# A change to a kernel

A Trainium2 kernel in Tile for eight cores. Each change is traced through the code before it is run; then its result is given, and at the end why.

## The inputs

From the reference program:

~~~python
kernel_name = 'mk_adaln_ffn_d2_seqx_r8_6ee376'
~~~

The reference program's inputs, by name, type and shape, before any split over the cores:

~~~text
x: bfloat16 [32, 128, 128]
fside_BxS_0: bfloat16 [32, 128]
cond_1024: bfloat16 [32, 128]
L0_cond_coeffs: bfloat16 [3, 3, 3]
L0_ffn_Wg: bfloat16 [128, 8]
L0_ffn_bg: bfloat16 [8]
L0_ffn_W1: bfloat16 [8, 128, 256]
L0_ffn_b1: bfloat16 [8, 256]
L0_ffn_W2: bfloat16 [8, 256, 128]
L0_ffn_b2: bfloat16 [8, 128]
L1_cond_Wx: bfloat16 [128, 128]
L1_cond_Wh: bfloat16 [128, 128]
L1_cond_b: bfloat16 [128]
L1_ffn_ln_scale: bfloat16 [128]
L1_ffn_ln_bias: bfloat16 [128]
L1_ffn_gate_w: bfloat16 [8, 128]
L1_ffn_Wg: bfloat16 [8, 128, 256]
L1_ffn_Wu: bfloat16 [8, 128, 256]
L1_ffn_Wd: bfloat16 [8, 256, 128]
L1_ffn_sWg: bfloat16 [128, 256]
L1_ffn_sWu: bfloat16 [128, 256]
L1_ffn_sWd: bfloat16 [256, 128]
~~~

## The kernel

This version passes the check below.

~~~python
import numpy as np
import ml_dtypes
from concourse import mybir
F32 = mybir.dt.float32
BF = mybir.dt.bfloat16
FP16 = mybir.dt.float16
AF = mybir.ActivationFunctionType
OP = mybir.AluOpType
AX = mybir.AxisListType
E = 8
D = 128
NB = 32
W = 2 * NB
FIRST = 3
SWEEPS = 7
def input_shard_spec():
    b = ("core_a", "core_b", "hbm")
    return {
        "x": (b, None, None),
        "fside_BxS_0": (b, None),
        "cond_1024": (b, None),
    }
def _bc(ap, n):
    return ap.unsqueeze(len(ap.shape)).to_broadcast(list(ap.shape) + [n])
def _top2_gates(nc, pool, pre, lg, inv_t, eps, gt):
    v = nc.vector
    t3 = lambda n: pool.tile([128, 2, E], F32, name=pre + n)
    t2 = lambda n: pool.tile([128, 2], F32, name=pre + n)
    z, s2, rd = t2("z"), t2("s2"), t2("rd")
    mx, d, th, sel, den, ex, es = (t3(n) for n in "mx d th sel den ex es".split())
    for r in range(2):
        v.max(out=mx[:, r, :], in_=lg[:, r, :])
    yield
    v.tensor_tensor(d[:], lg, _bc(mx[:, :, 0], E), OP.subtract)
    nc.scalar.activation(th[:], d[:], AF.Tanh, scale=0.5 * inv_t)
    yield
    v.tensor_tensor(sel[:], lg, _bc(mx[:, :, 1], E), OP.is_ge)
    yield
    v.tensor_scalar(den[:], th[:], -1.0, 1.0, OP.mult, OP.add)
    yield
    v.reciprocal(den[:], den[:])
    yield
    v.scalar_tensor_tensor(ex[:], th[:], 1.0, den[:], OP.add, OP.mult)
    yield
    v.tensor_tensor(es[:], ex[:], sel[:], OP.mult)
    yield
    v.tensor_reduce(z[:], ex[:], AX.X, OP.add)
    v.tensor_reduce(s2[:], es[:], AX.X, OP.add)
    yield
    v.scalar_tensor_tensor(rd[:], z[:], float(eps), s2[:], OP.mult, OP.add)
    yield
    v.reciprocal(rd[:], rd[:])
    yield
    v.tensor_tensor(gt, es[:], _bc(rd[:], E), OP.mult)
    yield
def kernel(tc, ins, outs):
    nc = tc.nc
    out = outs[0]
    v, s, pe, g = nc.vector, nc.scalar, nc.tensor, nc.gpsimd
    const_np = np.zeros((128, 140), np.float32)
    const_np[:, :128] = np.eye(128)
    for n in range(4):
        for a in range(3):
            for b in range(3):
                r = n * 9 + a * 3 + b
                const_np[r, 128:132] = (a >= 1, a == 0, a == 2, a != 2)
                const_np[r, 132:136] = (b >= 1, b == 0, b == 2, b != 2)
                const_np[r, 136 + n] = 1
    const_d = nc.inline_tensor(const_np.astype(ml_dtypes.bfloat16), "constbf")
    with tc.sbuf_pool(name="const", bufs=1) as cp, tc.sbuf_pool(name="work", bufs=1) as wp, \
            tc.sbuf_pool(name="rot", bufs=3) as rp, tc.psum_pool(name="ps", bufs=1) as pp:
        def A(shape=(128, 512), dt=F32, name="pA"):
            return pp.tile(list(shape), dt, name=name, tag="A", bufs=5)
        f, c = ins["fside_BxS_0"], ins["cond_1024"]
        FC = [cp.tile([36, 128], BF, name=f"FC{i}") for i in range(2)]
        nc.sync.dma_start(out=FC[1][:], in_=c[:, :].unsqueeze(1).to_broadcast([4, 9, 128]))
        CT = cp.tile([128, 140], BF, name="CT")
        nc.scalar.dma_start(out=CT[:], in_=const_d[:])
        nc.sync.dma_start(out=FC[0][:], in_=f[:, :].unsqueeze(1).to_broadcast([4, 9, 128]))
        I = CT[:, 0:128]
        mk = CT[0:36, 128:140]
        cf = cp.tile([36, 3], BF, name="cf")
        nc.gpsimd.dma_start(
            out=cf[:], in_=ins["L0_cond_coeffs"][:, :, :].rearrange("a b c -> (a b) c").unsqueeze(0).to_broadcast([4, 9, 3])
        )
        X = []
        for h in range(2):
            xt = cp.tile([128, 2, D], BF, name=f"X{h}")
            nc.scalar.dma_start(
                out=xt[:], in_=ins["x"][2 * h:2 * h + 2, :, :].flatten().rearrange("(p r d) -> p r d", p=128, r=2)
            )
            X.append(xt)
        s.preload_act_table(AF.Gelu)
        W1 = cp.tile([128, E, 256], BF, name="W1")
        W2 = cp.tile([128, E, 2, D], BF, name="W2")
        w1v = ins["L0_ffn_W1"][:, :, :].rearrange("e d h -> d e h")
        w2v = ins["L0_ffn_W2"][:, :, :].rearrange("e (p c) d -> p e c d", c=2)
        b1r = cp.tile([8, 256], BF, name="b1r")
        b2r = cp.tile([8, D], BF, name="b2r")
        nc.sync.dma_start(out=b1r[:], in_=ins["L0_ffn_b1"][:, :])
        nc.sync.dma_start(out=W1[:, 0:4, :], in_=w1v[:, 0:4, :])
        nc.sync.dma_start(out=W2[:, 0:4], in_=w2v[:, 0:4])
        nc.sync.dma_start(out=W1[:, 4:8, :], in_=w1v[:, 4:8, :])
        nc.sync.dma_start(out=W2[:, 4:8], in_=w2v[:, 4:8])
        nc.sync.dma_start(out=b2r[:], in_=ins["L0_ffn_b2"][:, :])
        Wg0 = cp.tile([128, E], BF, name="Wg0")
        nc.gpsimd.dma_start(out=Wg0[:], in_=ins["L0_ffn_Wg"][:, :])
        dz = cp.tile([128, 512], BF, name="dz")
        v.memset(dz[:], 0.0)
        bgp = cp.tile([128, 2, E], BF, name="bgp")
        v.memset(bgp[:], 0.0)
        nc.gpsimd.dma_start(out=bgp[0:1, :, :], in_=ins["L0_ffn_bg"][:].unsqueeze(0).to_broadcast([2, E]).unsqueeze(0))
        Wx = cp.tile([128, 128], BF, name="Wx")
        Wh = cp.tile([128, 128], BF, name="Wh")
        nc.sync.dma_start(out=Wx[:], in_=ins["L1_cond_Wx"][:, :])
        nc.sync.dma_start(out=Wh[:], in_=ins["L1_cond_Wh"][:, :])
        bpad = cp.tile([128, 128], BF, name="bpad")
        v.memset(bpad[:], 0.0)
        nc.gpsimd.dma_start(out=bpad[0:1, :], in_=ins["L1_cond_b"][:].unsqueeze(0))
        hc4 = cp.tile([4, 128], BF, name="hc4")
        nc.gpsimd.dma_start(out=hc4[:], in_=c[:, :])
        Wg = cp.tile([128, 9, 256], BF, name="Wg")
        Wu = cp.tile([128, 9, 256], BF, name="Wu")
        Wd = cp.tile([128, 9, 2, D], BF, name="Wd")
        gwr = cp.tile([8, 128], BF, name="gwr")
        nc.gpsimd.dma_start(out=gwr[:], in_=ins["L1_ffn_gate_w"][:, :])
        lnr = cp.tile([2, 128], BF, name="lnr")
        nc.gpsimd.dma_start(out=lnr[0:1, :], in_=ins["L1_ffn_ln_scale"][:].unsqueeze(0))
        nc.gpsimd.dma_start(out=lnr[1:2, :], in_=ins["L1_ffn_ln_bias"][:].unsqueeze(0))
        nc.gpsimd.dma_start(out=Wg[:, 8, :], in_=ins["L1_ffn_sWg"][:, :])
        nc.gpsimd.dma_start(out=Wu[:, 8, :], in_=ins["L1_ffn_sWu"][:, :])
        nc.gpsimd.dma_start(out=Wd[:, 8], in_=ins["L1_ffn_sWd"][:, :].rearrange("(p c) d -> p c d", c=2))
        nc.gpsimd.dma_start(out=Wg[:, 0:8, :], in_=ins["L1_ffn_Wg"][:, :, :].rearrange("e d h -> d e h"))
        nc.gpsimd.dma_start(out=Wu[:, 0:8, :], in_=ins["L1_ffn_Wu"][:, :, :].rearrange("e d h -> d e h"))
        nc.gpsimd.dma_start(out=Wd[:, 0:8], in_=ins["L1_ffn_Wd"][:, :, :].rearrange("e (p c) d -> p e c d", c=2))
        e0 = cp.tile([128, 128], BF, name="e0")
        v.memset(e0[:], 0.0)
        v.memset(e0[0:1, :], 1.0)
        ones16 = cp.tile([128, 256], BF, name="ones16")
        v.memset(ones16[:], 1.0)
        one1 = cp.tile([128, 1], FP16, name="one1")
        v.memset(one1[:], 1.0)
        mh = cp.tile([128, 2], F32, name="mh")
        g.memset(mh[:], -0.5)
        m128 = cp.tile([128, 128], F32, name="m128")
        g.memset(m128[:], 1.0 / 128)
        F36 = cp.tile([36, 3, 128], BF, name="F36")
        G36 = cp.tile([36, 2, 256], BF, name="G36")
        b1T = cp.tile([128, 2, 8], F32, name="b1T")
        h0T = cp.tile([128, 4], FP16, name="h0T")
        class Half:
            pass
        a, b = Half(), Half()
        for h, z in enumerate((a, b)):
            z.h = h
            z.xT = cp.tile([128, 256], BF, name=f"xT{h}")
            z.dW = cp.tile([128, 256], BF, name=f"dW{h}")
            z.gt0 = cp.tile([128, 2, E], F32, name=f"gtA{h}")
            z.gt1 = cp.tile([128, 2, E], F32, name=f"gtB{h}")
            z.yT = cp.tile([128, 256], BF, name=f"yT{h}")
            z.xp = cp.tile([128, 256], FP16, name=f"xp{h}")
            z.H = cp.tile([128, 256], FP16, name=f"H{h}")
            z.ends = [cp.tile([128, 2, NB + 1], FP16, name=f"end{h}{i}") for i in range(2)]
            z.mine = cp.tile([128, 2, D], BF, name=f"mine{h}")
            z.pend = []
        y1 = [wp.tile([36, 128], BF, name=f"y1{i}") for i in range(2)]
        y2 = [wp.tile([36, 128], BF, name=f"y2{i}") for i in range(2)]
        def warm(n):
            wz = A(name="wz")
            for _ in range(n):
                pe.matmul(wz[:], dz[:, 0:128], dz[:], start=True, stop=True)
        def powers():
            for i in (1, 0):
                v.tensor_scalar(y1[i][:], FC[i][:], mk[:, 4 * i:4 * i + 1], mk[:, 4 * i + 1:4 * i + 2], OP.mult, OP.add)
                v.tensor_scalar(y2[i][:], FC[i][:], mk[:, 4 * i + 2:4 * i + 3], mk[:, 4 * i + 3:4 * i + 4], OP.mult, OP.add)
                if i == 1:
                    gtab(0)
                    gtab(1)
            for i in (2, 1, 0):
                v.scalar_tensor_tensor(F36[:, i, :], y1[0][:], cf[:, i:i + 1], y2[0][:], OP.mult, OP.mult)
        def gtab(n):
            gv = G36[:, n // 2].rearrange("p (c n q) -> p n c q", c=2, n=2)[:, n % 2]
            v.scalar_tensor_tensor(gv, y1[1][:].rearrange("p (q c) -> p c q", c=2), mk[:, 8 + n:9 + n],
                                   y2[1][:].rearrange("p (q c) -> p c q", c=2), OP.mult, OP.mult)
        def transp(z):
            wps = A((128, 256), BF, name="wps")
            for r in range(2):
                pe.transpose(wps[:, r * 128:(r + 1) * 128], X[z.h][:, r, :], I)
            s.copy(z.xT[:], wps[:])
        def cond(z):
            h = z.h
            P01 = A((128, 2, 256), name="P01")
            P2 = A((128, 256), name="P2")
            for i in (2, 1, 0):
                pe.matmul(P2[:] if i == 2 else P01[:, i, :], F36[:, i, :], G36[:, h, :], start=True, stop=True)
            yield
            ta = wp.tile([128, 256], F32, name=f"ta{h}")
            v.tensor_tensor(ta[:], z.xT[:], P2[:], OP.mult)
            yield
            v.tensor_tensor(ta[:], ta[:], P01[:, 1, :], OP.add)
            yield
            v.tensor_tensor(ta[:], ta[:], z.xT[:], OP.mult)
            yield
            v.tensor_tensor(z.dW[:], ta[:], P01[:, 0, :], OP.add)
            yield
        def router0(z):
            h = z.h
            lp = A((128, 2, E), name="lp")
            pe.matmul(lp[:].rearrange("p r e -> p (r e)"), e0[:], bgp[:].rearrange("p r e -> p (r e)"), start=True,
                      stop=False, skip_group_check=True)
            for r in range(2):
                pe.matmul(lp[:, r, :], z.dW[:, r * 128:(r + 1) * 128], Wg0[:], start=False, stop=r == 1,
                          skip_group_check=True)
            lg = wp.tile([128, 2, E], F32, name=f"lg{h}")
            v.tensor_copy(lg[:], lp[:])
            yield
            yield from _top2_gates(nc, wp, f"a{h}", lg[:], 1.0 / 5.0, 1e-9, z.gt0[:])
            z.gb = wp.tile([128, 2, E], BF, name=f"gb0{h}")
            v.tensor_copy(z.gb[:], z.gt0[:])
            yield
        def gates_t(z):
            gTp = A((8, 256), name="gTp")
            for r in range(2):
                pe.matmul(gTp[:, r * 128:(r + 1) * 128], z.gb[:, r, :], I, start=True, stop=True)
            z.gT = wp.tile([8, 256], BF, name=f"gT{z.h}")
            v.tensor_copy(z.gT[:], gTp[:])
        def up0(z, e):
            z.u = A((128, 2, 256), name="u")
            z.hh = rp.tile([128, 2, 256], BF, name="h0", tag="h0")
            for cc in range(2):
                pe.matmul(z.u[:, cc, :], W1[:, e, cc::2], z.dW[:], start=True, stop=True)
        def gelu0(z, e, cc):
            s.activation(z.hh[:, cc, :], z.u[:, cc, :], AF.Gelu, bias=b1T[:, cc, e:e + 1])
        def down0(z, e, hh):
            if e % 2 == 0:
                z.oe = A((128, 2, 2, D), name="oe")
            for r in range(2):
                for cc in range(2):
                    pe.matmul(z.oe[:, e % 2, r, :], hh[:, cc, r * 128:(r + 1) * 128], W2[:, e, cc, :],
                              start=cc == 0, stop=cc == 1)
        def prod0(z, e):
            z.pr = rp.tile([128, 2, 2, D], BF, name="pr", tag="pr")
            gv_ = z.gt0[:, :, e:e + 2].rearrange("p r e -> p e r")
            v.tensor_tensor(z.pr[:], z.oe[:], _bc(gv_, D), OP.mult)
        def accum0(z, pr, e):
            for k in range(2):
                for r in range(2):
                    pe.matmul(z.yp[:, r * 128:(r + 1) * 128], pr[:, k, r, :], I, start=e + k + r == 0, stop=False,
                              skip_group_check=True)
        def experts0(z):
            prev = None
            pend = None
            for e in range(E + 1):
                if e == 0:
                    z.yp = pp.tile([128, 256], F32, name="yp", tag="acc", bufs=1)
                if e < E:
                    up0(z, e)
                    hh = z.hh
                    gelu0(z, e, 0)
                    yield
                    gelu0(z, e, 1)
                if e:
                    down0(z, e - 1, prev)
                    if e == 6:
                        gates_t(z)
                    if e % 2 == 0:
                        if pend is not None:
                            accum0(z, pend, e - 4)
                        prod0(z, e - 2)
                        pend = z.pr
                prev = hh
                yield
            pe.matmul(z.yp[:], b2r[:], z.gT[:], start=False, stop=False, skip_group_check=True)
            xp = A((128, 256), name="xp")
            pe.matmul(xp[:], Wx[:], z.xT[:], start=True, stop=False)
            pe.matmul(xp[:], bpad[:], ones16[:], start=False, stop=False)
            accum0(z, pend, 6)
            v.tensor_copy(z.yT[:], z.yp[:])
            yield
            pe.matmul(xp[:], Wx[:], z.yT[:], start=False, stop=True)
            v.tensor_scalar(z.xp[:], xp[:], 60000.0, -60000.0, OP.min, OP.max)
            yield
        def cls(ap, k):
            return ap.rearrange("p (c n q ch) -> p c ch n q", c=2, n=2, ch=2)[:, k % 2, k // 2]
        def rnn(z):
            for i in range(2):
                g.tensor_copy(z.ends[i][:, :, 0:1], h0T[:, 2 * z.h:2 * z.h + 2].unsqueeze(2))
            prev = None
            for w in range(SWEEPS):
                ps = pp.tile([128, 8, 2, NB], F32, name="step", tag="r", bufs=2)
                k0 = FIRST if w == 0 else 0
                xv = z.xp[:].rearrange("p (c n q ch) -> p ch c n q", c=2, n=2, ch=2)
                for ch in range(k0 // 2, 2):
                    kk = max(k0, 2 * ch)
                    pe.matmul(ps[:, kk:2 * ch + 2], I, xv[:, ch, kk - 2 * ch:], start=ch == k0 // 2, stop=False,
                              skip_group_check=True)
                if w:
                    prev = z.ends[(w + 1) % 2][:, :, 0:NB]
                for k in range(k0, 4):
                    if prev is not None:
                        pe.matmul(ps[:, k], Wh[:], prev, start=False, stop=True, skip_group_check=True)
                    if w == SWEEPS - 1:
                        dst = cls(z.H[:], k)
                    elif k == 3:
                        dst = z.ends[w % 2][:, :, 1:1 + NB]
                    else:
                        st = rp.tile([128, 2, NB], FP16, name="st", tag=f"st{z.h}")
                        dst = st[:]
                    s.activation(dst, ps[:, k], AF.Tanh)
                    prev = dst
                    yield
        def consts1():
            gwp = A((128, 8), name="gwp")
            pe.matmul(gwp[:], gwr[:], I[0:8, 0:8], start=True, stop=True)
            lnp = A((128, 2), name="lnp")
            pe.matmul(lnp[:], lnr[:], I[0:2, 0:2], start=True, stop=True)
            gw = cp.tile([128, 8], F32, name="gw")
            v.tensor_copy(gw[:], gwp[:])
            ln = cp.tile([128, 2], F32, name="ln")
            v.tensor_copy(ln[:], lnp[:])
            gs = cp.tile([128, 8], F32, name="gs")
            v.tensor_scalar(gs[:], gw[:], ln[:, 0:1], None, OP.mult)
            lnb = cp.tile([128, 128], F32, name="lnb")
            v.tensor_copy(lnb[:], ln[:, 1:2].to_broadcast([128, 128]))
            yield
            mean_p = A((128, 8), name="mean_p")
            pe.matmul(mean_p[:], m128[:], gs[:], start=True, stop=True)
            cb_p = A((128, 8), name="cb_p")
            pe.matmul(cb_p[:], lnb[:], gw[:], start=True, stop=True)
            gc = cp.tile([128, 8], F32, name="gc")
            v.tensor_tensor(gc[:], gs[:], mean_p[:], OP.subtract)
            v.tensor_copy(Rt[:, 0:8], gc[:])
            v.tensor_tensor(Rt[:, 9:17], gc[:], Rt[:, 0:8], OP.subtract)
            v.memset(Rt[:, 8:9], 1.0)
            v.tensor_copy(cb[:], cb_p[:])
            yield
        Rt = cp.tile([128, 17], BF, name="Rt")
        cb = cp.tile([128, 8], F32, name="cb")
        def router1(z):
            h = z.h
            hsq = wp.tile([128, 256], FP16, name=f"hsq{h}")
            v.tensor_tensor(hsq[:], z.H[:], z.H[:], OP.mult)
            rl = A((128, 2, 10), name="rl")
            for r in range(2):
                cs = slice(r * 128, (r + 1) * 128)
                pe.matmul(rl[:, r, 0:9], z.H[:, cs], Rt[:, 0:9], start=r == 0, stop=False, skip_group_check=True)
                pe.matmul(rl[:, r, 0:8], z.H[:, cs], Rt[:, 9:17], start=False, stop=False, skip_group_check=True)
                pe.matmul(rl[:, r, 9:10], hsq[:, cs], one1[:], start=False, stop=r == 1, skip_group_check=True)
            yield
            rs = wp.tile([128, 2, 10], F32, name=f"rs{h}")
            v.tensor_copy(rs[:], rl[:])
            mu2 = wp.tile([128, 2], F32, name=f"mu2{h}")
            v.scalar_tensor_tensor(mu2[:], rs[:, :, 8], -1.0 / 16384, rs[:, :, 8], OP.mult, OP.mult)
            var = wp.tile([128, 2], F32, name=f"var{h}")
            v.scalar_tensor_tensor(var[:], rs[:, :, 9], 1.0 / 128, mu2[:], OP.mult, OP.add)
            v.tensor_scalar(var[:], var[:], 0.0, 1e-5, OP.max, OP.add)
            rstd = wp.tile([128, 2], F32, name=f"rstd{h}")
            g.tensor_tensor(rstd[:], var[:], mh[:], OP.pow)
            yield
            lg = wp.tile([128, 2, E], F32, name=f"lgb{h}")
            v.tensor_tensor(lg[:], rs[:, :, 0:8], _bc(rstd[:], E), OP.mult)
            v.tensor_tensor(lg[:], lg[:], cb[:].unsqueeze(1).to_broadcast([128, 2, E]), OP.add)
            yield
            yield from _top2_gates(nc, wp, f"b{h}", lg[:], 1.0, 1e-5, z.gt1[:])
        ORDER = [8] + list(range(8))
        def gu1(z, e):
            z.gp, z.up = A((128, 2, 256), name="gp"), A((128, 2, 256), name="up")
            for cc in range(2):
                pe.matmul(z.gp[:, cc, :], Wg[:, e, cc::2], z.H[:], start=True, stop=True)
            for cc in range(2):
                pe.matmul(z.up[:, cc, :], Wu[:, e, cc::2], z.H[:], start=True, stop=True)
        def experts1(z, rt):
            nxt = lambda n: [next(rt, None) for _ in range(n)]
            accf = z.acc[:].rearrange("p r d -> p (r d)")
            oe, pend, ts = None, None, {}
            def accum(pend, last):
                for k in range(2):
                    pe.matmul(accf, I, pend[:, k].rearrange("p r d -> p (r d)"), start=False, stop=last and k == 1,
                              skip_group_check=True)
            for i in range(len(ORDER) + 1):
                if i < len(ORDER):
                    e = ORDER[i]
                    gp, up = z.gp, z.up
                    sg = rp.tile([128, 2, 256], BF, name="sg", tag="sg")
                    ts[i] = rp.tile([128, 2, 256], BF, name="t1", tag="t1")
                    s.activation(sg[:], gp[:], AF.Silu)
                    if i + 1 < len(ORDER):
                        gu1(z, ORDER[i + 1])
                    nxt((1, 1, 3, 3)[i] if i < 4 else 0)
                    yield
                    v.tensor_tensor(ts[i][:], sg[:], up[:], OP.mult)
                    nxt((1, 1, 3, 9)[i] if i < 4 else 0)
                if i:
                    e, t = ORDER[i - 1], ts.pop(i - 1)
                    if e == 8:
                        for r in range(2):
                            for cc in range(2):
                                pe.matmul(z.acc[:, r, :], t[:, cc, r * 128:(r + 1) * 128], Wd[:, e, cc, :],
                                          start=False, stop=False, skip_group_check=True)
                    else:
                        if e % 2 == 0:
                            oe = A((128, 2, 2, D), name="oe1")
                        for r in range(2):
                            for cc in range(2):
                                pe.matmul(oe[:, e % 2, r, :], t[:, cc, r * 128:(r + 1) * 128], Wd[:, e, cc, :],
                                          start=cc == 0, stop=cc == 1)
                        if e % 2 == 1:
                            if pend is not None:
                                accum(pend, False)
                            pend = rp.tile([128, 2, 2, D], BF, name="pr1", tag="pr")
                            gv_ = z.gt1[:, :, e - 1:e + 1].rearrange("p r e -> p e r")
                            v.tensor_tensor(pend[:], oe[:], _bc(gv_, D), OP.mult)
                    yield
            accum(pend, True)
            v.tensor_tensor(z.mine[:], z.acc[:], X[z.h][:], OP.add)
            yield
        def start1(z, rt):
            z.acc = pp.tile([128, 2, D], F32, name="acc", tag="acc", bufs=1)
            gu1(z, 8)
            next(rt)
            for r in range(2):
                pe.matmul(z.acc[:, r, :], z.yT[:, r * 128:(r + 1) * 128], I, start=r == 0, stop=False, skip_group_check=True)
        def ship(z):
            h = z.h
            every = cp.tile([128, 8, 256], BF, name=f"every{h}")
            with tc.collective(replica_groups=[list(range(8))], shared_outs=[every[:]], sems=1) as cc_:
                (recv,) = cc_.sems
                cc_.remote_dma_broadcast_einops(every[:], z.mine[:].rearrange("p r d -> p (r d)"), remote_sem=recv,
                                                repeat="R p f -> S p R f")
                cc_.wait_inc(recv, 16, acquire=[every[:]])
            ov = out[:, :, :].rearrange("(R h n) t d -> h R (n t d)", R=8, h=2)[h].rearrange("R (p f) -> p R f", p=128)
            nc.sync.dma_start(out=ov, in_=every[:])
        def step(gen, n=1):
            ok = True
            for _ in range(n):
                ok = next(gen, 0) is None
            return ok
        def drain(*gens):
            gens = list(gens)
            while gens:
                gens = [q for q in gens if step(q)]
        ET = mybir.EngineType
        with tc.manual_schedule(engines={ET.PE, ET.Activation, ET.DVE}):
            warm(8)
            b1p = A((128, 2, 8), name="b1p")
            transp(a)
            for cc in range(2):
                pe.matmul(b1p[:, cc, :], b1r[:, cc::2], I[0:8, 0:8], start=True, stop=True)
            transp(b)
            warm(2)
            powers()
            drain(cond(a))
            v.tensor_copy(b1T[:], b1p[:])
            l0a, l0b = experts0(a), experts0(b)
            rt = router0(a)
            step(l0a, 1)
            step(rt, 1)
            step(l0a, 2)
            step(rt, 4)
            gtab(2)
            step(rt, 1)
            gtab(3)
            cb_ = cond(b)
            step(cb_)
            step(l0a, 1)
            while step(rt):
                step(cb_)
            step(l0a, 2)
            drain(cb_)
            step(l0a, 4)
            h0p = A((128, 4), name="h0p")
            pe.matmul(h0p[:], hc4[:], I[0:4, 0:4], start=True, stop=True)
            v.tensor_scalar(h0T[:], h0p[:], 60000.0, -60000.0, OP.min, OP.max)
            rtb = router0(b)
            step(l0a, 7)
            step(l0b, 1)
            step(l0a, 1)
            step(l0b, 1)
            step(rtb, 1)
            drain(l0a)
            step(l0b, 1)
            ra, rb = rnn(a), rnn(b)
            while step(ra):
                step(rtb, 4)
                if not step(l0b):
                    break
            cs = consts1()
            while step(ra):
                step(rb)
                step(cs)
            rt = router1(a)
            start1(a, rt)
            l1a = experts1(a, rt)
            live = True
            while step(l1a):
                if live:
                    live = step(rb)
            drain(rb)
            ship(a)
            rt = router1(b)
            start1(b, rt)
            drain(experts1(b, rt))
            ship(b)
~~~

## The check

Each version is built for the chip and then run in the instruction-level simulator with its race detector on. The run must end, and the outputs must be finite and agree with the reference within bounds. A version can fail by a data race, a semaphore race, a deadlock, NaN or inf, wrong values, a read of memory that it has not written, or a refusal by the build. The simulator fills memory that was never written with NaN and refuses most reads of bytes that still belong to an earlier tile. Tile gives a tile its slot at its first write; tiles of one tag take their slots in the order in which the code first writes them, while other ready work may be reordered; a deadlock over slots is found when the kernel is built. The race detector takes semaphore waits and drains, with what follows from them, as order. Queue order serves between TensorE's matmuls and transposes, except in the row-tile case below; on another engine it does not order a compute instruction's write after an earlier compute instruction's read, whatever the distance. It also counts as data races, when nothing orders them, two engines on one PSUM bank and 32-partition quadrant, reads included; two matmuls from different row tiles of one tiling mode into one bank and quadrant; and two Pool instructions in which different Q7 cores both read or both write the same 16 partitions, the cores being counted from each operand's start partition. A wait on an engine's compute instruction covers its earlier compute instructions. Most reads of SBUF or PSUM bytes last written under another tensor's name are refused, padding included.

## Change 1, to the kernel above

~~~diff
--- before.py
+++ after.py
@@ -71,6 +71,7 @@
             tc.sbuf_pool(name="rot", bufs=3) as rp, tc.psum_pool(name="ps", bufs=1) as pp:
         def A(shape=(128, 512), dt=F32, name="pA"):
             return pp.tile(list(shape), dt, name=name, tag="A", bufs=5)
+        s.preload_act_table(AF.Gelu)
         f, c = ins["fside_BxS_0"], ins["cond_1024"]
         FC = [cp.tile([36, 128], BF, name=f"FC{i}") for i in range(2)]
         nc.sync.dma_start(out=FC[1][:], in_=c[:, :].unsqueeze(1).to_broadcast([4, 9, 128]))
@@ -90,7 +91,6 @@
                 out=xt[:], in_=ins["x"][2 * h:2 * h + 2, :, :].flatten().rearrange("(p r d) -> p r d", p=128, r=2)
             )
             X.append(xt)
-        s.preload_act_table(AF.Gelu)
         W1 = cp.tile([128, E, 256], BF, name="W1")
         W2 = cp.tile([128, E, 2, D], BF, name="W2")
         w1v = ins["L0_ffn_W1"][:, :, :].rearrange("e d h -> d e h")
@@ -170,12 +170,14 @@
             for _ in range(n):
                 pe.matmul(wz[:], dz[:, 0:128], dz[:], start=True, stop=True)
         def powers():
-            for i in (1, 0):
-                v.tensor_scalar(y1[i][:], FC[i][:], mk[:, 4 * i:4 * i + 1], mk[:, 4 * i + 1:4 * i + 2], OP.mult, OP.add)
-                v.tensor_scalar(y2[i][:], FC[i][:], mk[:, 4 * i + 2:4 * i + 3], mk[:, 4 * i + 3:4 * i + 4], OP.mult, OP.add)
-                if i == 1:
-                    gtab(0)
-                    gtab(1)
+            mf = wp.tile([36, 12], F32, name="mf")
+            v.tensor_copy(mf[:], mk)
+            s.activation(y1[0][:], FC[0][:], AF.Identity, scale=mf[:, 0:1], bias=mf[:, 1:2])
+            s.activation(y2[0][:], FC[0][:], AF.Identity, scale=mf[:, 2:3], bias=mf[:, 3:4])
+            v.tensor_scalar(y1[1][:], FC[1][:], mf[:, 4:5], mf[:, 5:6], OP.mult, OP.add)
+            v.tensor_scalar(y2[1][:], FC[1][:], mf[:, 6:7], mf[:, 7:8], OP.mult, OP.add)
+            gtab(0)
+            gtab(1)
             for i in (2, 1, 0):
                 v.scalar_tensor_tensor(F36[:, i, :], y1[0][:], cf[:, i:i + 1], y2[0][:], OP.mult, OP.mult)
         def gtab(n):
@@ -189,8 +191,8 @@
             s.copy(z.xT[:], wps[:])
         def cond(z):
             h = z.h
-            P01 = A((128, 2, 256), name="P01")
-            P2 = A((128, 256), name="P2")
+            P01 = pp.tile([128, 2, 256], F32, name="P01", tag="r", bufs=2)
+            P2 = A((128, 256), name="P2") if h == 0 else pp.tile([128, 512], F32, name="P2", tag="r", bufs=2)[:, 0:256]
             for i in (2, 1, 0):
                 pe.matmul(P2[:] if i == 2 else P01[:, i, :], F36[:, i, :], G36[:, h, :], start=True, stop=True)
             yield
@@ -362,7 +364,7 @@
             v.tensor_tensor(lg[:], lg[:], cb[:].unsqueeze(1).to_broadcast([128, 2, E]), OP.add)
             yield
             yield from _top2_gates(nc, wp, f"b{h}", lg[:], 1.0, 1e-5, z.gt1[:])
-        ORDER = [8] + list(range(8))
+        ORDERS = [[8] + list(range(8)), list(range(8)) + [8]]
         def gu1(z, e):
             z.gp, z.up = A((128, 2, 256), name="gp"), A((128, 2, 256), name="up")
             for cc in range(2):
@@ -372,7 +374,8 @@
         def experts1(z, rt):
             nxt = lambda n: [next(rt, None) for _ in range(n)]
             accf = z.acc[:].rearrange("p r d -> p (r d)")
-            oe, pend, ts = None, None, {}
+            oe, pend, ts, wait = None, None, {}, []
+            ORDER = ORDERS[z.h]
             def accum(pend, last):
                 for k in range(2):
                     pe.matmul(accf, I, pend[:, k].rearrange("p r d -> p (r d)"), start=False, stop=last and k == 1,
@@ -393,30 +396,38 @@
                 if i:
                     e, t = ORDER[i - 1], ts.pop(i - 1)
                     if e == 8:
+                        if pend is not None:
+                            accum(pend, False)
+                            pend = None
                         for r in range(2):
                             for cc in range(2):
                                 pe.matmul(z.acc[:, r, :], t[:, cc, r * 128:(r + 1) * 128], Wd[:, e, cc, :],
-                                          start=False, stop=False, skip_group_check=True)
+                                          start=False, stop=i == len(ORDER) and r + cc == 2, skip_group_check=True)
                     else:
                         if e % 2 == 0:
-                            oe = A((128, 2, 2, D), name="oe1")
+                            oe = A((128, 2, 2, D), name="oe1") if z.h == 0 else \
+                                pp.tile([128, 2, 2, D], F32, name="oe1", tag="r", bufs=2)
                         for r in range(2):
                             for cc in range(2):
                                 pe.matmul(oe[:, e % 2, r, :], t[:, cc, r * 128:(r + 1) * 128], Wd[:, e, cc, :],
                                           start=cc == 0, stop=cc == 1)
                         if e % 2 == 1:
-                            if pend is not None:
-                                accum(pend, False)
-                            pend = rp.tile([128, 2, 2, D], BF, name="pr1", tag="pr")
-                            gv_ = z.gt1[:, :, e - 1:e + 1].rearrange("p r e -> p e r")
-                            v.tensor_tensor(pend[:], oe[:], _bc(gv_, D), OP.mult)
+                            wait.append((e, oe))
+                    while wait and i >= 3:
+                        pe_, po = wait.pop(0)
+                        if pend is not None:
+                            accum(pend, False)
+                        pend = rp.tile([128, 2, 2, D], BF, name="pr1", tag="pr")
+                        gv_ = z.gt1[:, :, pe_ - 1:pe_ + 1].rearrange("p r e -> p e r")
+                        v.tensor_tensor(pend[:], po[:], _bc(gv_, D), OP.mult)
                     yield
-            accum(pend, True)
+            if pend is not None:
+                accum(pend, True)
             v.tensor_tensor(z.mine[:], z.acc[:], X[z.h][:], OP.add)
             yield
         def start1(z, rt):
             z.acc = pp.tile([128, 2, D], F32, name="acc", tag="acc", bufs=1)
-            gu1(z, 8)
+            gu1(z, ORDERS[z.h][0])
             next(rt)
             for r in range(2):
                 pe.matmul(z.acc[:, r, :], z.yT[:, r * 128:(r + 1) * 128], I, start=r == 0, stop=False, skip_group_check=True)
@@ -441,27 +452,30 @@
                 gens = [q for q in gens if step(q)]
         ET = mybir.EngineType
         with tc.manual_schedule(engines={ET.PE, ET.Activation, ET.DVE}):
-            warm(8)
+            warm(9)
             b1p = A((128, 2, 8), name="b1p")
             transp(a)
             for cc in range(2):
                 pe.matmul(b1p[:, cc, :], b1r[:, cc::2], I[0:8, 0:8], start=True, stop=True)
             transp(b)
-            warm(2)
             powers()
-            drain(cond(a))
+            gtab(2)
+            ca = cond(a)
+            step(ca)
+            cb_ = cond(b)
+            step(ca, 1)
+            gtab(3)
+            drain(ca)
             v.tensor_copy(b1T[:], b1p[:])
             l0a, l0b = experts0(a), experts0(b)
             rt = router0(a)
             step(l0a, 1)
             step(rt, 1)
             step(l0a, 2)
-            step(rt, 4)
-            gtab(2)
-            step(rt, 1)
-            gtab(3)
-            cb_ = cond(b)
             step(cb_)
+            step(rt, 2)
+            step(cb_, 1)
+            step(rt, 2)
             step(l0a, 1)
             while step(rt):
                 step(cb_)
~~~

### Trace

1. The hunks in order.
   - `s.preload_act_table(AF.Gelu)` moves above the first DMA.
   - `powers()` gains `mf` [36,12] fp32. `y1[0]` and `y2[0]` move to ScalarE, while `y1[1]` and `y2[1]` take their scalars from `mf`.
   - `cond`: `P01` moves from tag "A" to tag "r"; `P2` stays in "A" for a and goes to "r" for b, as a slice of a [128,512] tile.
   - `ORDERS` replaces `ORDER`; half b runs experts 0..7 and then 8.
   - `experts1` gains the `wait` list, an early `accum` before expert 8, a computed `stop`, and `oe1` in "r" for b.
   - `start1` issues `gu1(z, ORDERS[z.h][0])`.
   - In the main sequence `warm(8)` becomes `warm(9)`, `warm(2)` goes, `gtab(2)` and `gtab(3)` move up, and the `cond(b)` steps shift.

2. Preload. It reads no tile. `Gelu`, `Tanh` and `Silu` already alternate on this engine, and moving the preload changes no data. Closed.

3. `powers()` values. The old loop at i=0 used mk columns 0,1 and 2,3, and at i=1 columns 4,5 and 6,7. The new calls use `mf[:, 0:1]`, `mf[:, 1:2]`, `mf[:, 2:3]`, `mf[:, 3:4]`, then 4..7. Identity computes `scale*in + bias`, the same formula as mult then add, and the table entries 0 and 1 are exact in fp32.
   Is a per-partition scale legal on ScalarE? The Trainium skill's ScalarE page gives scale and bias as immediates or per-partition pointer operands, and lists identity among the cheap functions that every set carries. `mf` is fp32, starts at partition 0 and has 36 rows, as `FC[0]` does.
   The writer of `mf` is `v.tensor_copy(mf[:], mk)`, all 12 columns, emitted before both activations. Legal and written.

4. Can the move to ScalarE make a cycle? ScalarE order is copy `xT` a, copy `xT` b, then the two Identities. The copies wait for transposes, which are issued before `powers()`. The Identities wait for `mf` on VectorE, which waits only for the `CT` DMA. VectorE then does `y1[1]`, `y2[1]`, `gtab(0)`, `gtab(1)`, and F36, which waits for ScalarE. TensorE's next work, cond(a), waits for F36. Every edge points back in issue order, so no cycle forms.

5. G36 order. `gtab(0)` and `gtab(1)` fill `G36[:, 0]`; `gtab(2)` and `gtab(3)` fill `G36[:, 1]`. `step(ca)` reads `G36[:, 0, :]`, after `powers()`. Does anything read half 1 before `gtab(3)`? `cb_ = cond(b)` only makes the generator; its first matmul comes at `step(cb_)`, after `gtab(3)` and `drain(ca)`. Both halves are complete when read.

6. PSUM total: "A" 5, "acc" 1, "r" 2 makes 8 banks. Tag "r" now holds `step` (8*2*32*4 = 2048 B), `P01` (2*256*4 = 2048 B), the [128,512] tile (2048 B) and `oe1` (2*2*128*4 = 2048 B). All are one bank, so the total stays 8.

7. Tag "r" by first write. P01a takes slot 0; `i == 2` comes first in the loop, so P2b takes slot 1, then P01b needs slot 0. P01a's last reader is the `z.dW` add of a, emitted in `drain(ca)` before `step(cb_)`. The matmul therefore waits on work already ahead of it.
   The next tile is the first `step` of rnn(a). P2b's reader is the first `ta` multiply of b and P01b's the `dW` add, both done by `drain(cb_)`, well before `rnn`. No stale reader remains.
   Are unwritten P2b columns 256..511 ever read? `P2[:]` is the 0:256 slice, written in full by the matmul, and the multiply reads that slice only.

8. Tag "A" at the start: wz, wps(a), b1p, wps(b), P2a fill five slots. Next is u0, reusing the wz slot, then lp in wps(a)'s, then u1 in wps(b)'s. b1p is read by `v.tensor_copy(b1T[:], b1p[:])`, emitted before `experts0` is first stepped. `oe` takes P2a's slot, whose reader is the first `ta` multiply, and u2 takes b1p's. All releases precede their reusers.
   `b1T` is also written before the first `gelu0`.

9. cond(b) counts. The generator has five yields: two are stepped explicitly, and the rest by `while step(rt): step(cb_)` and `drain(cb_)`. `z.dW` of b is first read by `step(l0b, 1)`, later. Router0(a) finishes in that loop, ahead of `prod0`, which first runs in the following `step(l0a, 2)`.

10. Half b of `experts1`: is `gt1` written before the first product? router1 has 3 yields plus 11 in `_top2_gates`, so `gt` is written on the 14th `next`. Running count: start1 gives 1; i=0 gives 2 and 3; i=1 gives 4 and 5; i=2 gives 8 and 11; i=3 gives 14 before the `ts` multiply. At i=2, expert 1's outputs are queued in `wait`, because `i >= 3` is false. At i=3 the product is emitted, after the 14th. In the old order for b, expert 1 would fall at i=2, and the `wait` test covers exactly this.

11. `oe1` slots for b. i=1 (e=0) takes one "r" slot, i=3 (e=2) the other, while (0,1) is still unread until later in i=3. i=5 (e=4) needs the first slot, whose product was emitted at i=3. i=7 (e=6) needs the second, whose product came at i=4. The `step` tiles are gone, since `drain(rb)` precedes. Two slots suffice, and `po` keeps the older tile after `oe` is rebound.

12. Accumulation for b. i=4 adds (0,1), i=6 adds (2,3), i=8 adds (4,5) and leaves (6,7) in `pend`. At i=9, `e == 8` runs `accum(pend, False)`, sets `pend = None`, then adds the shared expert. Each pair is added once, and the final `if pend is not None` is skipped.
    `stop` is true only at r=1, cc=1; is the r=0 half left open when read? router0 has the same shape, `stop=r == 1` with `skip_group_check=True`, then a read of the whole `lp`. The PSUM page says the last-matmul flag has no effect on hardware. Data is complete either way.
    Expert 8 carries no gate, so no pairing is broken.

13. Half a. `ORDERS[0]` is the old order. At i=1 `pend` is None and `stop` is false. At i=3 expert 1 is appended and popped in the same trip. i=9 (e=7) leaves `pend` for `accum(pend, True)`. The emission matches the old code.

14. Tag "A" in experts1(b): gp0, up0, rl, gp1, up1 make five. gp2 and up2 reuse the slots of gp0, read by the i=0 `Silu`, and rl, read by the copy into `rs`. Tags "t1" and "pr" hold at most two live tiles out of three.

15. Weighing. The riskiest new access is P01b landing in P01a's bank; it is closed by `drain(ca)` being emitted before `step(cb_)`, with Tile's release wait. The `gt1` timing for b is closed by `while wait and i >= 3`. The remaining doubt is the ScalarE Identity with two pointer operands, which the skill supports. The forecast is a pass.

Verdict before the run: it passes the check (chance of passing: 90 in 100).

### Result

The version passed the check.

## Why change 1 passed

A near version read memory that it had not written, or went out of bounds:

~~~text
concourse.bass_interp.WorkerFailure: Worker process crashed during simulation: 1 (exit code 1), 2 (exit code 1), 3 (exit code 1), 4 (exit code 1), 7 (exit code 1)
Worker 1 raised RuntimeError: Attempt to read data for sbuf tensor gtB1_187 (id: 50) accessed memory that's uninitialized
(The other workers' errors are in this exception's `raised`, and on stderr.)
~~~

From that version to this one:

~~~diff
--- before.py
+++ after.py
@@ -375,5 +375,5 @@
             nxt = lambda n: [next(rt, None) for _ in range(n)]
             accf = z.acc[:].rearrange("p r d -> p (r d)")
-            oe, pend, ts = None, None, {}
+            oe, pend, ts, wait = None, None, {}, []
             ORDER = ORDERS[z.h]
             def accum(pend, last):
@@ -413,9 +413,12 @@
                                           start=cc == 0, stop=cc == 1)
                         if e % 2 == 1:
-                            if pend is not None:
-                                accum(pend, False)
-                            pend = rp.tile([128, 2, 2, D], BF, name="pr1", tag="pr")
-                            gv_ = z.gt1[:, :, e - 1:e + 1].rearrange("p r e -> p e r")
-                            v.tensor_tensor(pend[:], oe[:], _bc(gv_, D), OP.mult)
+                            wait.append((e, oe))
+                    while wait and i >= 3:
+                        pe_, po = wait.pop(0)
+                        if pend is not None:
+                            accum(pend, False)
+                        pend = rp.tile([128, 2, 2, D], BF, name="pr1", tag="pr")
+                        gv_ = z.gt1[:, :, pe_ - 1:pe_ + 1].rearrange("p r e -> p e r")
+                        v.tensor_tensor(pend[:], po[:], _bc(gv_, D), OP.mult)
                     yield
             if pend is not None:
~~~

The version could most easily have broken at half b's first gated product. `ORDERS[1]` starts with experts 0 and 1, so that pair's outputs are ready at i=2. `z.gt1` of half b is written by the last multiply of `_top2_gates`, on the 14th `next` of `router1`: 3 yields, then 11. `start1` takes 1, i=0 brings the count to 3, i=1 to 5 and i=2 to 11; the first call at i=3, `nxt(3)`, reaches 14. `while wait and i >= 3` holds the pair (0,1) until i=3, after that write has been emitted.

The near version multiplied as soon as `e % 2 == 1`, so its product came at i=2, three calls too early. Its message names `gtB1`, which is `z.gt1` of half 1, as uninitialized. The message does not name the instruction, but the only reader of `z.gt1` in the code is `v.tensor_tensor(pend[:], oe[:], _bc(gv_, D), OP.mult)`.

The deciding rule comes from the message: a VectorE multiply's read emitted before any write of its tile is refused. The code supplies the order. Half a is safe even without the line, because expert 8 goes first and its pair (0,1) completes at i=3.

On a chip. No chip run of this version is shown, and a pass in the simulator leaves that open.

The trace in hindsight. The forecast was right. One sentence of step 10 is false: it says that in the old order expert 1 would fall at i=2. In the old order, with expert 8 first, it falls at i=3, as step 13 has it; the new order of half b moves it to i=2. Step 10 decided it: its recount (1, 3, 5, 11, 14) places the gate write at i=3 and names the `i >= 3` test as what covers the new order. It also has expert 1's outputs ready at i=2 in the new order, which is where the near version failed. Step 11 rightly follows the consequence, a second `oe1` taken while the first is unread; two "r" slots hold both. The pass settles, for the simulator, the doubt left in step 15 about Identity with two pointer operands, and the reuse of tag "r" in step 7.

To carry over. When a change reorders consumers fed by a generator that is stepped by hand, recount the steps taken before the first consumer against the step that performs the write. A consumer moved one trip earlier can read a tile not yet written.
